# A change to a kernel

A Trainium2 kernel in raw Bass. Each change is traced through the code before it is run; then its result is given, and at the end why.

## The inputs

From the reference program:

~~~python
kernel_name = 'mk_adj_preln_d2_adj_r2_e63b28'
~~~

The reference program's inputs, by name, type and shape:

~~~text
x: float32 [32, 256, 384]
adj: bool [32, 256, 256]
L0_gnn_Wq: float32 [384, 384]
L0_gnn_bq: float32 [384]
L0_gnn_Wk: float32 [384, 384]
L0_gnn_bk: float32 [384]
L0_gnn_Wv: float32 [384, 384]
L0_gnn_bv: float32 [384]
L0_gnn_Wf: float32 [384, 384]
L0_gnn_bf: float32 [384]
L1_gnn_W: float32 [12, 384, 32]
L1_gnn_b: float32 [32]
L1_gnn_w_src: float32 [12, 32, 1]
L1_gnn_w_dst: float32 [12, 32, 1]
L1_gnn_H_w: float32 [384, 384]
L1_gnn_H_b: float32 [384]
~~~

## The kernel

This version passes the check below. Parts that the changes do not touch are left out, as marked.

~~~python
from contextlib import ExitStack
import numpy as np
import concourse.bass as bass
from concourse import mybir
F32, F16, BF16, U8 = mybir.dt.float32, mybir.dt.float16, mybir.dt.bfloat16, mybir.dt.uint8
ALU = mybir.AluOpType
ACT = mybir.ActivationFunctionType
AX_X = mybir.AxisListType.X
RMAX = bass.bass_isa.ReduceOp.max
P = 128
T = 256
H = 384
NT = T // P
NC = H // P
H0, D0 = 6, 64
H1, D1 = 12, 32
BIG = 9.0e15
ALPHA = 0.2
EPS = 1e-5
XS = 1024.0
WS = 16384.0
VS = 2.0 ** -16
# ... lines 23 to 56 stand in the diff
        B SCORE_PROD 0, A NORMP0 0, A NORMP0 1, B MASK1 0, A NORMP0 2, A NORMP0 3, C ELU_BIAS 0, P MASK0 0,
        A NORMP0 4, A NORMP0 5, C OUT_SUM 0, B GATES 0, A RSTD1 0, A NORM1 0, L RSTD0 0, P RES_ROW 0, B SKIP 0,
# ... lines 59 to 65 stand in the diff
    def __init__(self, ref, reg=None):
        self.ref, self.reg = ref, reg
    def back(self, k):
        return Batch(self.ref - k, self.reg)
    def value(self):
        return self.ref if self.reg is None else self.reg * 2 + self.ref
class Count:
    def __init__(self, n_batch, engine, per_step, unit=1):
        self.order, self.per_step, self.unit, self.n = ORDERS[engine], per_step, unit, n_batch
        self.starts = {-2: 0}
        for it in range(-2, n_batch + 3):
            self.starts[it + 1] = self.starts[it] + sum(per_step[s] for ph, s, _ in self.order if self._on(ph, it, s))
        self.per = self.starts[5] - self.starts[4]
    def _on(self, phase, it, step):
        return step in self.per_step and 0 <= it - LAG[phase] < self.n
    def _ahead(self, batch, step, idx):
        assert 0 <= batch.ref < self.n, (step, batch.ref)
        it = batch.ref + next(LAG[ph] for ph, s, i in self.order if (s, i) == (step, idx))
        n = self.starts[it]
        for ph, s, i in self.order:
            if (s, i) == (step, idx):
                return n
            if self._on(ph, it, s):
                n += self.per_step[s]
    def _value(self, batch, n):
        v = n * self.unit
        return v if batch.reg is None else batch.reg * (2 * self.per * self.unit) + v
    def before(self, batch, step, idx=0, less=0):
        return self._value(batch, self._ahead(batch, step, idx) - less)
    def some_before(self, batch, step, idx=0, less=0):
        return self._ahead(batch, step, idx) - less > 0
    def after(self, batch, step, idx=0, k=None):
        return self._value(batch, self._ahead(batch, step, idx) + (self.per_step[step] if k is None else k))
class Jobs(Count):
# ... lines 100 to 105 left out
    def used(self, batch, step, idx):
        return self._ahead(batch, step, idx) >= self.BANKS
    def before(self, batch, step, idx=0):
        v = self._ahead(batch, step, idx) // self.BANKS
        return v if batch.reg is None else batch.reg * (2 * self.per // self.BANKS) + v
    def after(self, batch, step, idx=0):
        return self.before(batch, step, idx) + 1
def build(nc, x, adj, w_all, bq, bk, bv, bf, gat_b, w_src, w_dst, gate_b, out):
    NB = x.shape[0]
# ... lines 115 to 120 left out
    with ExitStack() as ctx:
        def sb(name, shape, dt=F32):
            return ctx.enter_context(nc.sbuf_tensor(name, shape, dt))
        def sem(name):
            return ctx.enter_context(nc.semaphore(name))
# ... lines 126 to 147 left out
        ident = sb("ident", [P, P])
        ident_b = sb("ident_b", [P, P], BF16)
        pick = sb("pick", [P, H1, P], BF16)
        half = sb("half", [P, NT])
        xb = [sb(f"xb{i}", [P, NT, H]) for i in range(2)]
        adj_raw = [sb(f"adj_raw{i}", [P, NT, T], U8) for i in range(2)]
        mask0 = sb("mask0", [P, NT, T])
        mask1 = sb("mask1", [P, NT, T])
        bn = [sb(f"bn{i}", [P, NT, 6]) for i in range(2)]
        mv = [sb(f"mv{i}", [P, NT, 2]) for i in range(2)]
        nmean = sb("nmean", [P, 2, NT])
        veps = sb("veps", [P, 2, NT])
# ... lines 160 to 165 stand in the diff
        y0 = sb("y0", [P, YB, 2, T])
        p0 = sb("p0", [P, 3, 2, T])
        min0 = sb("min0", [P, 6, 2])
        sum0 = sb("sum0", [P, 6, 2])
        rec0 = sb("rec0", [P, 6, 2])
        pT0 = sb("pT0", [P, 2, 2, NT, T])
        c16 = sb("c16", [P, 2, 3, T], F16)
        xc = sb("xc", [P, NT, H])
# ... lines 174 to 180 left out
        nd_parts = sb("nd_parts", [P, NT, 3, H1], BF16)
        ndT = [sb(f"ndT{i}", [P, T], BF16) for i in range(2)]
# ... lines 183 to 216 left out
        s_pool_const = sem("s_pool_const")
# ... lines 218 to 222 left out
        n_job = Jobs(NB)
        s_full = [sem(f"s_job_made{i}") for i in range(Jobs.BANKS)]
        s_done = [sem(f"s_job_taken{i}") for i in range(Jobs.BANKS)]
        s_mask0, n_mask0 = sem("s_mask0"), Count(NB, "POOL", {"MASK0": 1})
        s_mask1, n_mask1 = sem("s_mask1"), Count(NB, "POOL", {"MASK1": 1})
        s_bn, n_bn = sem("s_bn_stats"), Count(NB, "DVE", {"STATS0": 1, "STATS1": 1})
        s_mv, n_mv = sem("s_mean_var"), Count(NB, "DVE", {"STATS0": 1, "AGGREGATE1": 1})
        s_veps, n_veps = sem("s_veps"), Count(NB, "POOL", {"RSTD0": 1, "RSTD1": 1})
        s_rstd, n_rstd = sem("s_rstd"), Count(NB, "POOL", {"RSTD0": 1, "RSTD1": 1})
# ... lines 232 to 239 stand in the diff
        s_rec0, n_np0 = sem("s_reciprocal0"), Count(NB, "DVE", {"NORMP0": 1})
        s_p0 = sem("s_probs0")
        s_t, n_t = sem("s_probs_transposed"), Count(NB, "PE", {"PT0": 1, "PT1": 1})
        s_pT = sem("s_pT_in_sbuf")
        s_xc, n_xc = sem("s_residual_row"), Count(NB, "POOL", {"RES_ROW": 1})
        s_th, n_th = sem("s_tanh_heads"), Count(NB, "ACT", {"HEADS": 1})
        s_prod, n_prod = sem("s_score_products"), Count(NB, "POOL", {"SCORE_PROD": 1})
        s_halves, n_halves = sem("s_score_halves_added"), Count(NB, "POOL", {"SCORE_PROD": 1})
        s_sd, n_sd = sem("s_score_parts"), Count(NB, "DVE", {"SCORE_SUM": 5})
        s_nd, n_nd = sem("s_dst_middle_part"), Count(NB, "DVE", {"SCORE_SUM": 1})
        s_gate_b = sem("s_gate_bias_parts")
        s_hskip, n_hskip = sem("s_skip_h"), Count(NB, "DVE", {"SKIP_H": 1})
        s_gate, n_gate = sem("s_gates"), Count(NB, "POOL", {"GATES": 1})
        s_ungate, n_ungate = sem("s_ungated_h"), Count(NB, "POOL", {"SKIP": 1})
        s_skip, n_skip = sem("s_skip"), Count(NB, "POOL", {"SKIP": 1})
        s_db, n_db = sem("s_dst_rows"), Count(NB, "PE", {"DST": 1})
        s_d5, n_d5 = sem("s_dst_rows_scaled"), Count(NB, "ACT", {"SCALED": 1})
        s_lk, n_lk = sem("s_leaky"), Count(NB, "DVE", {"SCORES1": 2})
        s_y1, n_y1 = sem("s_masked1"), Count(NB, "DVE", {"SCORES1": 1})
        s_e1, n_e1 = sem("s_exp1"), Count(NB, "ACT", {"EXP1": 1})
        s_rec1, n_rec1 = sem("s_reciprocal1"), Count(NB, "DVE", {"RECIP1": 1})
        s_ob, n_ob = sem("s_elu_bias"), Count(NB, "POOL", {"ELU_BIAS": 1})
        s_om, n_om = sem("s_elu_negative"), Count(NB, "ACT", {"ELU_RELU": 1})
        s_oe, n_oe = sem("s_elu_exp"), Count(NB, "ACT", {"ELU_EXP": 1})
        s_fin, n_fin = sem("s_finish"), Count(NB, "DVE", {"FINISH": 1})
        s_sum, n_sum = sem("s_output_rows"), Count(NB, "POOL", {"OUT_SUM": 1})
        s_out, n_out = sem("s_stored"), Count(NB, "SP", {"STORE": 1}, 16)
        def ready(eng, value):
            if isinstance(value, int):
                return value
            if eng.engine not in count_regs:
                count_regs[eng.engine] = [eng.alloc_register(f"count{i}_{eng.engine.name}") for i in range(3)]
            regs = count_regs[eng.engine]
            regs.append(regs.pop(0))
            eng.reg_mov(regs[-1], value)
            return regs[-1]
        count_regs = {}
# ... lines 277 to 282 stand in the diff
        def walk(eng, order, parts, after={}):
            def iteration(it, reg=None):
                for phase, step, idx in order:
                    b = Batch(it - LAG[phase], reg)
                    if step in parts and 0 <= b.ref < NB:
                        parts[step](b, b.ref % 2, idx)
            for n in range(-2, 4):
                iteration(n)
                if n in after:
                    after[n]()
            with eng.Fori(0, LOOP) as j:
                iteration(4, j)
                iteration(5, j)
            for n in range(NB - 2, NB + 3):
                iteration(n)
        block = ctx.enter_context(nc.Block())
        @block.sync
        def _(sp):
# ... lines 301 to 306 left out
            def load_weight(w):
                sp.dma_start(stage[w], w_v[w]).then_inc(s_w[w], 16)
            def load_others():
                for dst, src in small:
                    sp.dma_start(dst, src).then_inc(s_small, 16)
# ... lines 312 to 317 left out
            def load_x(b, par, _):
                x_b = of_batch(x_v, b, "a p t h -> (a p) t h")
                if b.ref >= 2:
                    sp.wait_ge(s_norm0, n_norm0.after(b.back(2), "NORM0"))
                    sp.wait_ge(s_xc, n_xc.after(b.back(2), "RES_ROW"))
                sp.dma_start(xb[par][:], x_b).then_inc(s_x[par], 16)
            def load_adj(b, par, _):
                adj_b = of_batch(adj_v, b, "a p t m -> (a p) t m")
                if b.ref >= 2:
                    used = ready(sp, n_mask1.after(b.back(2), "MASK1"))
# ... lines 328 to 338 stand in the diff
            mm = nc.tensor.matmul
            pe.wait_ge(s_w[WF], 16)
            pe.wait_ge(s_bvw, 1)
            for c in range(NC):
                last = mm(pt_ps[0][:, 0:H], bv_w[:, c, :], stage[WF][:, c, :], start=c == 0, stop=c == NC - 1)
            last.then_inc(s_row, 1)
            pe.wait_ge(s_pool_const, 8)
# ... lines 346 to 348 left out
            def bank_free(b, step, idx, needs=()):
                bank, made, taken, _ = job(b, step, idx)
                wait_taken(b, needs, n_job.bank(b, step, idx))
                if n_job.used(b, step, idx):
                    pe.wait_ge(taken, n_job.before(b, step, idx))
                return bank, made
            def wait_taken(b, needs, but=None):
                last = {n_job.bank(b, step, idx): (step, idx) for step, idx in needs}
# ... lines 357 to 368 stand in the diff
                    mm(bank[:, 0:H], ones_b[:], gate_b3[:], start=True, stop=False)
                    n = 1
                for c in range(NC):
                    for i, j in TERMS:
                        last = mm(bank[:, 0:H], rows[:, i, c, t * P:(t + 1) * P], w16[:, w, j, c, :],
                                  start=n == 0, stop=(c, i, j) == (NC - 1, *TERMS[-1]))
                        n += 1
                return last
# ... lines 377 to 383 stand in the diff
                            last = mm(bank[:, 0:T], w16[:, w, i, c, p * P:(p + 1) * P], h16[0][:, j, c, :],
                                      start=n == 0, stop=n == 3 * NC - 1)
# ... lines 386 to 396 stand in the diff
                to_rows(bank, h16[0], t, WV).then_inc(made, 1)
            def qk(b, par, p):
                wait_taken(b, (("Q", p), ("K", p)))
                if p == 2:
                    pe.wait_ge(s_y0, n_y0.after(b, "SCORES0", 2))
                elif p == 1:
                    if b.ref >= 2:
                        pe.wait_ge(s_y1, n_y1.after(b.back(2), "SCORES1", 11))
                    elif b.ref == 1:
                        pe.wait_ge(s_y0, n_y0.after(b.back(1), "SCORES0", 5))
                    pe.wait_ge(s_y0, n_y0.after(b, "SCORES0", 0))
                elif b.ref >= 2:
                    pe.wait_ge(s_lk, n_lk.after(b.back(2), "SCORES1", 11))
                elif b.ref == 1:
                    pe.wait_ge(s_y0, n_y0.after(b.back(1), "SCORES0", 4))
                for qt in range(NT):
                    for hh in range(2):
                        r = slice(D0 * hh, D0 * (hh + 1))
                        last = mm(unit_ps[(2 * p + hh) % 3][:, qt * T:(qt + 1) * T],
                                  qT[par][r, p, qt * P:(qt + 1) * P], kT[par][r, p, :], start=True, stop=True)
# ... lines 417 to 423 stand in the diff
                    pe.wait_ge(s_y0, n_y0.after(b.back(-1), "SCORES0", c + 3))
                else:
                    pe.wait_ge(s_lk, n_lk.after(b.back(1), "SCORES1", 2 * c + 9))
                for hh in range(2):
                    last = mm(unit_ps[c % 2][:, hh * T:(hh + 1) * T], pick[:, 2 * c + hh, :], ndT[par][:],
                              start=True, stop=True)
                last.then_inc(s_db, 1)
            def transpose_probs(b, step, u, probs):
                if n_t.some_before(b, step, u, 1):
                    pe.wait_ge(s_pT, n_t.before(b, step, u, 1))
# ... lines 434 to 438 left out
            def pt0(b, par, u):
                pe.wait_ge(s_p0, n_np0.after(b, "NORMP0", u))
                transpose_probs(b, "PT0", u, p0)
            def pt1(b, par, u):
                pe.wait_ge(s_e1, n_e1.after(b, "EXP1", u))
                transpose_probs(b, "PT1", u, p1)
            def pv0(b, par, p):
                pe.wait_ge(s_pT, n_t.after(b, "PT0", 2 * p + 1))
                bank, made = bank_free(b, "PV0", p, (("V", 0), ("V", 1)) if p == 0 else ())
                for kt in range(NT):
                    for hh in range(2):
                        h = 2 * p + hh
                        last = mm(bank[D0 * hh:D0 * (hh + 1), 0:T], vv[par][:, kt, h * D0:(h + 1) * D0],
                                  pT0[:, p % 2, hh, kt, :], start=kt == 0, stop=kt == NT - 1)
                last.then_inc(made, 1)
            def out0(b, par, t):
# ... lines 455 to 468 stand in the diff
                if b.ref == 0 and t == 0:
# ... lines 470 to 486 stand in the diff
                for kt in range(NT):
                    for q in range(4):
                        h = 4 * g + q
                        last = mm(bank[D1 * q:D1 * (q + 1), 0:T], hv[par][:, kt, h * D1:(h + 1) * D1],
                                  pT1[:, g % 2, q, kt, :], start=kt == 0, stop=kt == NT - 1,
                                  tile_position=(0, D1 * q))
                last.then_inc(made, 1)
            def out_t(b, par, t):
                bank, made = bank_free(b, "OUT_T", t, [("PV1", g) for g in range(3)] if t == 0 else ())
                for g in range(3):
# ... lines 497 to 504 stand in the diff
        def _(act):
            op = nc.scalar.activation
            def sum_weight(w):
                if w:
# ... lines 509 to 518 left out
            for w in (WQ, WK, WF, WV):
                high_weight(w)
            for w in (WH, WG):
                sum_weight(w)
            def made(b, step, idx=0):
# ... lines 524 to 537 stand in the diff
                    high_weight(WG)
                bank, taken = made(b, "Q", p)
                op(qT[par][:, p, :], bank[:, 0:T], ACT.Identity, bias=bq_c[:, p:p + 1],
                   scale=post_q[:]).then_inc(taken, 1)
            def v(b, par, t):
                bank, taken = made(b, "V", t)
                op(vv[par][:, t, :], bank[:, 0:H], ACT.Copy, scale=VS).then_inc(taken, 1)
            def exp0(b, par, u):
                act.wait_ge(s_y0, n_y0.after(b, "SCORES0", u))
                if n_t.some_before(b, "PT0", u, 2):
                    act.wait_ge(s_t, n_t.before(b, "PT0", u, 2))
# ... lines 549 to 552 left out
            def pt0(b, par, u):
                p, hh = divmod(u, 2)
                act.wait_ge(s_t, n_t.after(b, "PT0", u))
                op(pT0[:, p % 2, hh, :, :].rearrange("p k (t q) -> p t k q", t=NT),
                   pt_ps[u % 2][:].rearrange("p (t k q) -> p t k q", t=NT, k=NT), ACT.Copy).then_inc(s_pT, 1)
            def pv0(b, par, p):
                bank, _ = made(b, "PV0", p)
                op(c16[:, 0, p, :], bank[:, 0:T], ACT.Copy).then_inc(s_hi0, 1)
            def heads(b, par, t):
                bank, taken = made(b, "HEADS", t)
                if t == 0 and b.ref >= 1:
                    act.wait_ge(s_prod, n_prod.after(b.back(1), "SCORE_PROD"))
                op(th[:, t, :], bank[:, 0:H], ACT.Tanh, scale=post[:, WH:WH + 1]).then_inc(s_th, 1)
                op(hv[par][:, t, :], bank[:, 0:H], ACT.Copy, scale=post[:, WH:WH + 1]).then_inc(taken, 1)
            def gate_(b, par, t):
                bank, taken = made(b, "GATE", t)
                if t == 0 and b.ref >= 1:
                    act.wait_ge(s_gate, n_gate.after(b.back(1), "GATES"))
                op(gtanh[:, t, :], bank[:, 0:H], ACT.Tanh, scale=post_g[:]).then_inc(taken, 1)
            def scaled(b, par, c):
                act.wait_ge(s_db, n_db.after(b, "DST", c))
                if n_y1.some_before(b, "SCORES1", 2 * c, 2):
                    act.wait_ge(s_y1, n_y1.before(b, "SCORES1", 2 * c, 2))
                op(dst5[:, c % 2].rearrange("p h t -> p (h t)"), unit_ps[c % 2][:], ACT.Copy,
                   scale=ALPHA).then_inc(s_d5, 1)
            def exp1(b, par, u):
                c, t = divmod(u, 2)
                act.wait_ge(s_y1, n_y1.after(b, "SCORES1", u))
                if n_t.some_before(b, "PT1", u, 2):
                    act.wait_ge(s_t, n_t.before(b, "PT1", u, 2))
                if u == 0 and b.ref >= 1:
                    act.wait_ge(s_rec1, n_rec1.after(b.back(1), "RECIP1"))
# ... lines 585 to 589 left out
            def pt1(b, par, u):
                c, t = divmod(u, 2)
                g, q_ = divmod(2 * c, 4)
                act.wait_ge(s_t, n_t.after(b, "PT1", u))
                op(pT1[:, g % 2, q_:q_ + 2, :, t * P:(t + 1) * P],
                   pt_ps[u % 2][:].rearrange("p (h k q) -> p h k q", h=2, k=NT), ACT.Copy).then_inc(s_pT, 1)
            def elu_relu(b, par, _):
                act.wait_ge(s_ob, n_ob.after(b, "ELU_BIAS"))
                op(o1m[:], o1[:], ACT.Relu, scale=-1.0).then_inc(s_om, 1)
# ... lines 599 to 605 stand in the diff
        def _(dve):
            chain = [0]
            def own(ins):
                chain[0] += 1
                ins.then_inc(s_setup, 1)
                dve.wait_ge(s_setup, chain[0])
            V = nc.vector
# ... lines 613 to 640 left out
            def next_weights():
                low_weight(WF)
                low_weight(WV)
                dve.wait_ge(s_row, 1)
                V.tensor_tensor(out0_row[:], pt_ps[0][:, 0:H], out0_row[:], ALU.add).then_inc(s_rowdone, 1)
            def gate_bias():
# ... lines 647 to 656 left out
                V.tensor_scalar(post_g[:], post[:, WG:WG + 1], 0.5, None, ALU.mult).then_inc(s_gate_b, 1)
            scales(0)
            scales(1)
            def aggregate(b, k, step, idx=0):
                written = ready(dve, n_bn.after(b, step, idx))
                dve.wait_ge(s_pool_const, 8)
# ... lines 663 to 666 left out
            def stats0(b, par, _):
# ... lines 668 to 674 left out
            def stats1(b, par, t):
                _, _, taken, value = job(b, "OUT0", t)
                dve.wait_ge(taken, value)
                V.bn_stats(bn[1][:, t, :], x2[par][:, t, :]).then_inc(s_bn, 1)
            def aggregate1(b, par, _):
                aggregate(b, 1, "STATS1", 1)
            def made(b, step, idx=0):
# ... lines 682 to 707 stand in the diff
                    low_weight(WG)
                    gate_bias()
            def scores0(b, par, u):
                masks = ready(dve, n_mask0.after(b, "MASK0"))
                scores = ready(dve, n_qk.after(b, "QK", u // 2))
                used = ready(dve, n_e0.before(b, "EXP0", u, YB - 1))
                dve.wait_ge(s_pool_const, 8)
# ... lines 715 to 717 left out
                if n_e0.some_before(b, "EXP0", u, YB - 1):
                    dve.wait_ge(s_e0, used)
# ... lines 720 to 724 left out
            def normp0(b, par, u):
                dve.wait_ge(s_e0, n_e0.after(b, "EXP0", u))
                V.reciprocal(rec0[:, u, :], sum0[:, u, :]).then_inc(s_rec0, 1)
            def pv0(b, par, p):
                dve.wait_ge(s_hi0, n_hi0.after(b, "PV0", p))
                bank, _, taken, _ = job(b, "PV0", p)
                V.tensor_tensor(c16[:, 1, p, :], bank[:, 0:T], c16[:, 0, p, :], ALU.subtract).then_inc(taken, 1)
            def out0(b, par, t):
                bank, taken = made(b, "OUT0", t)
                if t == 0:
                    dve.wait_ge(s_xc, n_xc.after(b, "RES_ROW"))
                    if b.ref >= 2:
                        dve.wait_ge(s_skip, n_skip.after(b.back(2), "SKIP"))
                V.scalar_tensor_tensor(x2[par][:, t, :], bank[:, 0:H], post_f[:], xc[:, t, :],
                                       ALU.mult, ALU.add).then_inc(taken, 1)
            def skip_h(b, par, _):
                dve.wait_ge(s_norm1, n_norm1.after(b, "NORM1"))
                if b.ref >= 1:
                    dve.wait_ge(s_ungate, n_ungate.after(b.back(1), "SKIP"))
                V.tensor_scalar(hskip[:], xn[1][:], 0.0, 1.0 / XS, ALU.max, ALU.mult).then_inc(s_hskip, 1)
            def score_sum(b, par, _):
                dve.wait_ge(s_halves, n_halves.after(b, "SCORE_PROD"))
                for i, dst_ in enumerate((s8[par], nd)):
# ... lines 748 to 750 left out
                dve.wait_ge(s_sd, n_sd.after(b, "SCORE_SUM", 0, 2))
                V.tensor_copy(nd_parts[:, :, 0, :], nd[:]).then_inc(s_sd, 1)
                dve.wait_ge(s_sd, n_sd.after(b, "SCORE_SUM", 0, 3))
                V.tensor_tensor(nd_r[:], nd[:], nd_parts[:, :, 0, :], ALU.subtract).then_inc(s_sd, 1)
                dve.wait_ge(s_sd, n_sd.after(b, "SCORE_SUM", 0, 4))
# ... lines 756 to 764 stand in the diff
                    dve.wait_ge(s_mask1, n_mask1.after(b, "MASK1"))
                if t == 0:
                    dve.wait_ge(s_d5, n_d5.after(b, "SCALED", c))
                bank, leaky = unit_ps[c % 2], unit_ps[2]
                if n_e1.some_before(b, "EXP1", u, YB - 1):
                    dve.wait_ge(s_e1, n_e1.before(b, "EXP1", u, YB - 1))
                if u >= 1:
                    dve.wait_ge(s_y1, n_y1.after(b, "SCORES1", u - 1))
                elif b.ref + 1 < NB:
                    dve.wait_ge(s_y0, n_y0.after(b.back(-1), "SCORES0", 5))
                else:
                    dve.wait_ge(s_y1, n_y1.after(b.back(1), "SCORES1", 11))
# ... lines 777 to 781 left out
                for hh in range(2):
                    written = ready(dve, n_lk.after(b, "SCORES1", u, hh + 1))
                    dve.wait_ge(s_pool_const, 8)
# ... lines 785 to 788 left out
            def pv1(b, par, g):
                bank, taken = made(b, "PV1", g)
                V.tensor_copy(oT[:, g, :], bank[:, 0:T]).then_inc(taken, 1)
            def recip1(b, par, _):
                dve.wait_ge(s_e1, n_e1.after(b, "EXP1", 11))
                V.reciprocal(rec1[:].rearrange("p t h -> p (t h)"),
                             sum1[:].rearrange("p t h -> p (t h)")).then_inc(s_rec1, 1)
            def out_t(b, par, t):
                bank, taken = made(b, "OUT_T", t)
                if t == 0:
                    dve.wait_ge(s_rec1, n_rec1.after(b, "RECIP1"))
                V.tensor_tensor(o1[:, t, :].rearrange("p (h e) -> p h e", e=D1),
                                bank[:, 0:H].rearrange("p (h e) -> p h e", e=D1),
                                rec1[:, t, :].unsqueeze(2).broadcast_to([P, H1, D1]), ALU.mult).then_inc(taken, 1)
            def finish(b, par, k):
                if k == 0:
                    dve.wait_ge(s_oe, n_oe.after(b, "ELU_EXP"))
                    V.scalar_tensor_tensor(o1m[:], o1[:], 0.0, o1m[:], ALU.max, ALU.add).then_inc(s_fin, 1)
                else:
                    dve.wait_ge(s_fin, n_fin.after(b, "FINISH", 0))
# ... lines 809 to 817 stand in the diff
        def _(pool):
            G = nc.gpsimd
            G.memset(ident[:], 0.0).then_inc(s_pool_const, 1)
            G.memset(pick[:], 0.0).then_inc(s_pool_const, 1)
            G.memset(ones_b[:], 1.0)
            G.memset(half[:], -0.5).then_inc(s_pool_const, 1)
            pool.wait_ge(s_pool_const, 3)
            G.affine_select(out=ident[:], in_=ident[:], compare_op=ALU.not_equal, fill=1.0, base=0,
                            pattern=[[-1, P]], channel_multiplier=1).then_inc(s_pool_const, 1)
            for i in range(3):
                G.affine_select(out=pick[:], in_=pick[:], compare_op=ALU.not_equal, fill=1.0, base=-H1 * i,
                                pattern=[[-1, H1], [0, P]], channel_multiplier=1).then_inc(s_pool_const, 1)
                pool.wait_ge(s_pool_const, 5 + i)
            def largest_sums(pair):
                at = slice(2 * pair, 2 * pair + 2)
                pool.wait_ge(s_wsum, 2 * pair + 2)
                G.partition_all_reduce(wsum_all[:, at], wsum[:, at], P, RMAX).then_inc(s_wsum_all, 1)
# ... lines 835 to 837 left out
            G.tensor_copy(ident_b[:], ident[:]).then_inc(s_pool_const, 1)
            largest_sums(1)
            def make_mask0(b, par, _):
                here = ready(pool, loaded(b))
                read = ready(pool, n_y0.after(b.back(1), "SCORES0", 5)) if b.ref >= 1 else None
                pool.wait_ge(s_pool_const, 8)
                pool.wait_ge(s_adj[par], here)
                if b.ref >= 1:
                    pool.wait_ge(s_y0, read)
                G.tensor_scalar(mask0[:], adj_raw[par][:], -1.0, -BIG, ALU.add, ALU.mult).then_inc(s_mask0, 1)
            def make_mask1(b, par, _):
                here = ready(pool, loaded(b))
                read = ready(pool, n_y1.after(b.back(1), "SCORES1", 11)) if b.ref >= 1 else None
                pool.wait_ge(s_pool_const, 8)
                pool.wait_ge(s_adj[par], here)
                if b.ref >= 1:
                    pool.wait_ge(s_y1, read)
                G.tensor_scalar(mask1[:], adj_raw[par][:], -1.0, -BIG, ALU.add, ALU.mult).then_inc(s_mask1, 1)
            def make_rstd(k, step, sstep):
                def part(b, par, _):
                    here = ready(pool, n_mv.after(b, sstep))
                    pool.wait_ge(s_pool_const, 8)
                    pool.wait_ge(s_mv, here)
                    G.tensor_scalar(nmean[:, k, :], mv[k][:, :, 0], -1.0, 1.0, ALU.mult, ALU.mult)
                    G.tensor_scalar(veps[:, k, :], mv[k][:, :, 1], EPS, XS ** -2, ALU.add, ALU.mult).then_inc(s_veps, 1)
# ... lines 863 to 896 stand in the diff
                pool.wait_ge(s_rec0, here)
                for hh in range(2):
                    last = G.tensor_scalar(p0[:, u % 3, hh, :], p0[:, u % 3, hh, :], rec0[:, u, hh:hh + 1], 1.0,
                                           ALU.mult, ALU.mult)
                last.then_inc(s_p0, 1)
            def res_row(b, par, _):
# ... lines 903 to 905 left out
                else:
                    for t in range(NT):
                        _, _, taken, value = job(b.back(1), "OUT0", t)
                        pool.wait_ge(taken, value)
                G.tensor_tensor(xc[:], xb[par][:], out0_row[:].unsqueeze(1).broadcast_to([P, NT, H]),
                                ALU.add).then_inc(s_xc, 1)
            def score_prod(b, par, _):
                pool.wait_ge(s_th, n_th.after(b, "HEADS", 1))
                if b.ref >= 1:
                    pool.wait_ge(s_sd, n_sd.after(b.back(1), "SCORE_SUM"))
# ... lines 916 to 923 left out
                G.tensor_tensor(halves[0], halves[0], halves[1], ALU.add).then_inc(s_halves, 1)
            def gates(b, par, _):
                jobs_ = [job(b, "GATE", t) for t in range(NT)]
                tanh = [ready(pool, value) for _, _, _, value in jobs_]
                used = ready(pool, n_fin.after(b.back(2), "FINISH", 1)) if b.ref >= 2 else None
# ... lines 929 to 941 left out
            def elu_bias(b, par, _):
                for t in range(NT):
                    _, _, taken, value = job(b, "OUT_T", t)
# ... lines 945 to 984 left out
~~~

## The check

Each version is built for the chip and then run in the instruction-level simulator with its race detector on. The run must end, and the outputs must be finite and agree with the reference within bounds. A version can fail by a data race, a semaphore race, a deadlock, NaN or inf, wrong values, a read of memory that it has not written, or a refusal by the build. The simulator fills memory that was never written with NaN and refuses most reads of bytes that still belong to an earlier tile.

## Change 1, to the kernel above

~~~diff
--- before.py
+++ after.py
@@ -23,34 +23,34 @@
 WQ, WK, WF, WV, WH, WG = range(6)
 YB = 3
 TERMS = ((0, 0), (0, 1), (1, 0))
-JOBS = {"LN_T0": 1, "Q": 1, "K": 1, "V": 1, "PV0": 1, "OUT0": 1, "LN_T1": 1, "HEADS": 1, "GATE": 1,
+JOBS = {"Q": 1, "K": 1, "V": 1, "PV0": 1, "OUT0": 1, "HEADS": 1, "GATE": 1,
         "DST_T": 1, "PV1": 1, "OUT_T": 1}
 LAG = {"L": -2, "P": -1, "A": 0, "B": 1, "C": 2, "D": 3}
 def steps(text):
     return [(phase, step, int(idx)) for phase, step, idx in (entry.split() for entry in text.split(","))]
 ORDERS = {
     "PE": steps("""
-        C PT1 9, A QK 0, B GATE 0, A QK 1, C PT1 10, C PT1 11, B GATE 1, P LN_T0 0, A PT0 0, C PV1 2, B DST_T 0,
-        A QK 2, A PT0 1, C OUT_T 0, P LN_T0 1, B DST 0, C OUT_T 1, A PT0 2, A PV0 0, B DST 1, P Q 0, A PT0 3,
+        C PT1 9, A QK 0, B GATE 0, A QK 1, C PT1 10, C PT1 11, B GATE 1, A PT0 0, C PV1 2, B DST_T 0, B DST_T 1,
+        A QK 2, A PT0 1, C OUT_T 0, B DST 0, C OUT_T 1, A PT0 2, A PV0 0, B DST 1, P Q 0, A PT0 3,
         P K 0, P K 1, A PT0 4, P Q 1, A PT0 5, A PV0 1, A PV0 2, B DST 2, B PT1 0, B DST 3, B PT1 1, A OUT0 0,
-        B PT1 2, A OUT0 1, B PT1 3, P Q 2, B DST 4, B PT1 4, P V 0, P V 1, B PT1 5, A LN_T1 0, A LN_T1 1, P K 2,
+        B PT1 2, A OUT0 1, B PT1 3, P Q 2, B DST 4, B PT1 4, P V 0, P V 1, B PT1 5, P K 2,
         B PT1 6, B DST 5, A HEADS 0, A HEADS 1, B PT1 7, B PV1 0, B PT1 8, B PV1 1
     """),
     "ACT": steps("""
         C PT1 8, C EXP1 10, C PT1 9, C EXP1 11, A EXP0 0, B GATE 0, A EXP0 1, C PT1 10, C PT1 11, B GATE 1,
-        P LN_T0 0, A EXP0 2, A EXP0 3, A PT0 0, A PT0 1, P LN_T0 1, B SCALED 0, A EXP0 4, A PT0 2, A PV0 0,
+        A EXP0 2, A EXP0 3, A PT0 0, A PT0 1, B SCALED 0, A EXP0 4, A PT0 2, A PV0 0,
         A EXP0 5, B SCALED 1, P Q 0, B EXP1 0, C ELU_RELU 0, A PT0 3, C ELU_EXP 0, A PT0 4, A PT0 5, B EXP1 1,
         A PV0 1, P Q 1, A PV0 2, B SCALED 2, B EXP1 2, B PT1 0, B EXP1 3, B PT1 1, B PT1 2, B SCALED 3,
-        B EXP1 4, B PT1 3, B SCALED 4, B PT1 4, P Q 2, B EXP1 5, P V 0, B EXP1 6, P V 1, A LN_T1 0, A LN_T1 1,
+        B EXP1 4, B PT1 3, B SCALED 4, B PT1 4, P Q 2, B EXP1 5, P V 0, B EXP1 6, P V 1,
         B PT1 5, B EXP1 7, B SCALED 5, B PT1 6, B EXP1 8, A HEADS 0, A HEADS 1, B PT1 7, B EXP1 9
     """),
     "DVE": steps("""
         C SCORES1 10, C SCORES1 11, C PV1 0, A SCORES0 0, C PV1 1, A SCORES0 1, A NORMP0 0, C RECIP1 0,
-        A SCORES0 2, A SCORES0 3, A NORMP0 1, B SCORE_SUM 0, P LN_T0 0, A NORMP0 2, C PV1 2, B DST_T 0,
-        B SKIP_H 0, A SCORES0 4, A NORMP0 3, C OUT_T 0, A SCORES0 5, P LN_T0 1, C OUT_T 1, B SCORES1 0, A PV0 0,
+        A SCORES0 2, A SCORES0 3, A NORMP0 1, B SCORE_SUM 0, A NORMP0 2, C PV1 2, B DST_T 0, B DST_T 1,
+        B SKIP_H 0, A SCORES0 4, A NORMP0 3, C OUT_T 0, A SCORES0 5, C OUT_T 1, B SCORES1 0, A PV0 0,
         A NORMP0 4, B SCORES1 1, A NORMP0 5, P K 0, B SCORES1 2, P K 1, C FINISH 0, B SCORES1 3, A PV0 1,
         A PV0 2, C FINISH 1, B SCORES1 4, A OUT0 0, B SCORES1 5, A OUT0 1, A STATS1 0, A STATS1 1,
-        A AGGREGATE1 0, B SCORES1 6, L STATS0 0, B SCORES1 7, A LN_T1 0, A LN_T1 1, B SCORES1 8, P K 2,
+        A AGGREGATE1 0, B SCORES1 6, L STATS0 0, B SCORES1 7, B SCORES1 8, P K 2,
         B SCORES1 9
     """),
     "POOL": steps("""
@@ -59,7 +59,7 @@
         L NORM0 0
     """),
     "SP": steps("""
-        P LOAD_ADJ 0, L LOAD_X 0, C STORE 0
+        P LOAD_ADJ 0, P PARTS_T 0, L LOAD_X 0, A PARTS_T 1, C STORE 0
     """),
 }
 class Batch:
@@ -160,6 +160,7 @@
         rstd = [sb(f"rstd{i}", [P, NT]) for i in range(2)]
         xn = [sb(f"xn{i}", [P, NT, H]) for i in range(2)]
         h16 = [sb(f"h16_{i}", [P, 2, NC, T], F16) for i in range(2)]
+        hrow = [sb(f"hrow{i}", [P, NT, 2, H], F16) for i in range(2)]
         qT = [sb(f"qT{i}", [P, 3, T]) for i in range(2)]
         kT = [sb(f"kT{i}", [P, 3, T]) for i in range(2)]
         vv = [sb(f"vv{i}", [P, NT, H]) for i in range(2)]
@@ -232,8 +233,11 @@
         s_norm0, n_norm0 = sem("s_normalised0"), Count(NB, "POOL", {"NORM0": 1})
         s_norm1, n_norm1 = sem("s_normalised1"), Count(NB, "POOL", {"NORM1": 1})
         s_q, n_q = sem("s_q_in_sbuf"), Count(NB, "ACT", {"Q": 1})
-        s_hi0, n_hi0 = sem("s_high_part0"), Count(NB, "ACT", {"LN_T0": 1, "PV0": 1})
-        s_hi1, n_hi1 = sem("s_high_part1"), Count(NB, "ACT", {"LN_T1": 1})
+        s_hi0, n_hi0 = sem("s_high_part0"), Count(NB, "ACT", {"PV0": 1})
+        s_hrow, n_hrow = sem("s_high_rows"), Count(NB, "POOL", {"NORM0": 1, "NORM1": 1})
+        s_split, n_split = ([sem(f"s_parts_in_rows{i}") for i in range(2)],
+                            [Count(NB, "POOL", {f"NORM{i}": 1}) for i in range(2)])
+        s_hT = [sem(f"s_parts_transposed{i}") for i in range(2)]
         s_qk, n_qk = sem("s_scores0"), Count(NB, "PE", {"QK": 1})
         s_y0, n_y0 = sem("s_masked0"), Count(NB, "DVE", {"SCORES0": 1})
         s_e0, n_e0 = sem("s_exp0"), Count(NB, "ACT", {"EXP0": 1})
@@ -277,6 +281,12 @@
         def loaded(b):
             v = 16 * (b.ref // 2 + 1)
             return v if b.reg is None else b.reg * 16 + v
+        def transposed(b):
+            v = 16 * NT * (b.ref + 1)
+            return v if b.reg is None else b.reg * (2 * 16 * NT) + v
+        def last_reader(b, k):
+            readers = ((("Q", 2), ("K", 2), ("V", 1)), (("HEADS", 1), ("GATE", 1)))[k]
+            return max(readers, key=lambda reader: n_job._ahead(b, *reader))
         def job(b, step, idx=0):
             i = n_job.bank(b, step, idx)
             return job_ps[i], s_full[i], s_done[i], n_job.after(b, step, idx)
@@ -328,11 +338,24 @@
                     sp.wait_ge(s_pool_const, 8)
                     sp.wait_ge(s_mask1, used)
                 sp.dma_start(adj_raw[par][:], adj_b).then_inc(s_adj[par], 16)
+            def parts_t(b, par, k):
+                done = ready(sp, n_split[k].after(b, f"NORM{k}"))
+                if b.ref >= 1:
+                    _, made, _, value = job(b.back(1), *last_reader(b.back(1), k))
+                    read = ready(sp, value)
+                sp.wait_ge(s_pool_const, 8)
+                sp.wait_ge(s_split[k], done)
+                if b.ref >= 1:
+                    sp.wait_ge(made, read)
+                for t in range(NT):
+                    sp.dma_start_transpose(
+                        h16[k][:, :, :, t * P:(t + 1) * P].rearrange("p j c t -> p (j c) t"),
+                        hrow[k][:, t].rearrange("p j n -> p (j n)")).then_inc(s_hT[k], 16)
             def store(b, par, _):
                 out_b = of_batch(out_v, b, "a p t h -> (a p) t h")
                 sp.wait_ge(s_sum, n_sum.after(b, "OUT_SUM"))
                 sp.dma_start(out_b, y[:]).then_inc(s_out, 16)
-            walk(sp, ORDERS["SP"], {"LOAD_X": load_x, "LOAD_ADJ": load_adj, "STORE": store}, {-2: load_others})
+            walk(sp, ORDERS["SP"], {"LOAD_X": load_x, "LOAD_ADJ": load_adj, "STORE": store, "PARTS_T": parts_t}, {-2: load_others})
             sp.wait_ge(s_out, 16 * NB)
         @block.tensor
         def _(pe):
@@ -357,12 +380,6 @@
                 for bank, (step, idx) in last.items():
                     if bank != but:
                         pe.wait_ge(s_done[bank], n_job.after(b, step, idx))
-            def transpose_norm(bank, src, k):
-                for i, c in enumerate((0, 1) if k == 0 else (2,)):
-                    for t in range(NT):
-                        last = nc.tensor.transpose(bank[:, i * T + t * P:i * T + (t + 1) * P],
-                                                   src[:, t, c * P:(c + 1) * P], ident[:])
-                return last
             def to_rows(bank, rows, t, w, bias=False):
                 n = 0
                 if bias:
@@ -377,7 +394,9 @@
             def to_columns(step, w):
                 def part(b, par, p):
                     first_use(b, p, w)
-                    bank, made = bank_free(b, step, p, (("LN_T0", 0), ("LN_T0", 1)) if (step, p) == ("Q", 0) else ())
+                    if (step, p) == ("Q", 0):
+                        pe.wait_ge(s_hT[0], transposed(b))
+                    bank, made = bank_free(b, step, p)
                     n = 0
                     for c in range(NC):
                         for i, j in TERMS:
@@ -386,11 +405,6 @@
                             n += 1
                     last.then_inc(made, 1)
                 return part
-            def ln_t0(b, par, k):
-                if k == 0:
-                    pe.wait_ge(s_norm0, n_norm0.after(b, "NORM0"))
-                bank, made = bank_free(b, "LN_T0", k)
-                transpose_norm(bank, xn[0], k).then_inc(made, 1)
             def v(b, par, t):
                 first_use(b, t, WV)
                 bank, made = bank_free(b, "V", t)
@@ -417,7 +431,7 @@
                 last.then_inc(s_qk, 1)
             def dst(b, par, c):
                 if c == 0:
-                    wait_taken(b, (("DST_T", 0),))
+                    wait_taken(b, (("DST_T", 0), ("DST_T", 1)))
                 if c >= 2:
                     pe.wait_ge(s_lk, n_lk.after(b, "SCORES1", 2 * c - 3))
                 elif b.ref + 1 < NB:
@@ -455,14 +469,11 @@
                 first_use(b, t, WF)
                 bank, made = bank_free(b, "OUT0", t, [("PV0", p) for p in range(3)] if t == 0 else ())
                 to_rows(bank, c16, t, WF).then_inc(made, 1)
-            def ln_t1(b, par, k):
-                if k == 0:
-                    pe.wait_ge(s_norm1, n_norm1.after(b, "NORM1"))
-                bank, made = bank_free(b, "LN_T1", k)
-                transpose_norm(bank, xn[1], k).then_inc(made, 1)
             def heads(b, par, t):
                 first_use(b, t, WH)
-                bank, made = bank_free(b, "HEADS", t, (("LN_T1", 0), ("LN_T1", 1)) if t == 0 else ())
+                if t == 0:
+                    pe.wait_ge(s_hT[1], transposed(b))
+                bank, made = bank_free(b, "HEADS", t)
                 to_rows(bank, h16[1], t, WH).then_inc(made, 1)
             def gate_proj(b, par, t):
                 first_use(b, t, WG)
@@ -470,17 +481,14 @@
                     pe.wait_ge(s_gate_b, 1)
                 bank, made = bank_free(b, "GATE", t)
                 to_rows(bank, h16[1], t, WG, bias=True).then_inc(made, 1)
-            def dst_t(b, par, _):
-                bank, made, taken, _ = job(b, "DST_T")
-                parts, free = ready(pe, n_sd.after(b, "SCORE_SUM")), ready(pe, n_job.before(b, "DST_T"))
+            def dst_t(b, par, t):
+                bank, made, taken, _ = job(b, "DST_T", t)
+                parts, free = ready(pe, n_sd.after(b, "SCORE_SUM")), ready(pe, n_job.before(b, "DST_T", t))
                 pe.wait_ge(s_pool_const, 8)
                 pe.wait_ge(s_sd, parts)
                 pe.wait_ge(taken, free)
-                view = bank[:].bitcast(BF16)
-                for t in range(NT):
-                    last = nc.tensor.transpose(view[0:3 * H1, t * P:(t + 1) * P],
-                                               nd_parts[:, t].rearrange("p a h -> p (a h)"), ident_b[:])
-                last.then_inc(made, 1)
+                nc.tensor.transpose(bank[:].bitcast(BF16)[0:3 * H1, 0:P],
+                                    nd_parts[:, t].rearrange("p a h -> p (a h)"), ident_b[:]).then_inc(made, 1)
             def pv1(b, par, g):
                 pe.wait_ge(s_pT, n_t.after(b, "PT1", 4 * g + 3))
                 bank, made = bank_free(b, "PV1", g)
@@ -497,8 +505,8 @@
                     last = nc.tensor.transpose(bank[:, g * P:(g + 1) * P], oT[:, g, t * P:(t + 1) * P], ident[:])
                 last.then_inc(made, 1)
             walk(pe, ORDERS["PE"],
-                 {"LN_T0": ln_t0, "Q": to_columns("Q", WQ), "K": to_columns("K", WK), "V": v, "QK": qk,
-                  "PT0": pt0, "PV0": pv0, "OUT0": out0, "LN_T1": ln_t1, "HEADS": heads, "GATE": gate_proj,
+                 {"Q": to_columns("Q", WQ), "K": to_columns("K", WK), "V": v, "QK": qk,
+                  "PT0": pt0, "PV0": pv0, "OUT0": out0, "HEADS": heads, "GATE": gate_proj,
                   "DST_T": dst_t, "DST": dst, "PT1": pt1, "PV1": pv1, "OUT_T": out_t},
                  {-1: lambda: pe.wait_ge(s_rowdone, 1)})
         @block.scalar
@@ -524,14 +532,6 @@
                 bank, full, taken, value = job(b, step, idx)
                 act.wait_ge(full, value)
                 return bank, taken
-            def high_part(bank, h, k):
-                c = slice(0, 2) if k == 0 else slice(2, 3)
-                n = (c.stop - c.start) * T
-                return op(h[:, 0, c, :], bank[:, 0:n].rearrange("p (c t) -> p c t", t=T), ACT.Relu)
-            def ln_t0(b, par, k):
-                high_part(made(b, "LN_T0", k)[0], h16[0], k).then_inc(s_hi0, 1)
-            def ln_t1(b, par, k):
-                high_part(made(b, "LN_T1", k)[0], h16[1], k).then_inc(s_hi1, 1)
             def q(b, par, p):
                 if b.ref == 0 and p == 1:
                     high_weight(WH)
@@ -599,7 +599,7 @@
             def elu_exp(b, par, _):
                 act.wait_ge(s_om, n_om.after(b, "ELU_RELU"))
                 op(o1m[:], o1m[:], ACT.Exp, scale=-1.0).then_inc(s_oe, 1)
-            walk(act, ORDERS["ACT"], {"LN_T0": ln_t0, "Q": q, "V": v, "EXP0": exp0, "PT0": pt0, "PV0": pv0, "LN_T1": ln_t1,
+            walk(act, ORDERS["ACT"], {"Q": q, "V": v, "EXP0": exp0, "PT0": pt0, "PV0": pv0,
                        "HEADS": heads, "GATE": gate_, "SCALED": scaled, "EXP1": exp1, "PT1": pt1,
                        "ELU_RELU": elu_relu, "ELU_EXP": elu_exp})
         @block.vector
@@ -682,26 +682,12 @@
                 bank, full, taken, value = job(b, step, idx)
                 dve.wait_ge(full, value)
                 return bank, taken
-            def low_part(b, step, h, k):
-                bank, _, taken, _ = job(b, step, k)
-                c = slice(0, 2) if k == 0 else slice(2, 3)
-                n = (c.stop - c.start) * T
-                V.scalar_tensor_tensor(h[:, 1, c, :].rearrange("p c t -> p (c t)"), bank[:, 0:n], 0.0,
-                                       h[:, 0, c, :].rearrange("p c t -> p (c t)"),
-                                       ALU.max, ALU.subtract).then_inc(taken, 1)
-            def ln_t0(b, par, k):
-                dve.wait_ge(s_hi0, n_hi0.after(b, "LN_T0", k))
-                low_part(b, "LN_T0", h16[0], k)
-                if b.ref == 0 and k == 1:
-                    next_weights()
-            def ln_t1(b, par, k):
-                dve.wait_ge(s_hi1, n_hi1.after(b, "LN_T1", k))
-                low_part(b, "LN_T1", h16[1], k)
             def k_(b, par, p):
                 bank, taken = made(b, "K", p)
                 V.tensor_scalar(kT[par][:, p, :], bank[:, 0:T], post[:, WK:WK + 1], bk_c[:, p:p + 1],
                                 ALU.mult, ALU.add).then_inc(taken, 1)
                 if b.ref == 0 and p == 0:
+                    next_weights()
                     scales(WH // 2)
                 if b.ref == 0 and p == 1:
                     low_weight(WH)
@@ -756,9 +742,10 @@
                 V.tensor_copy(nd_parts[:, :, 1, :], nd_r[:]).then_inc(s_nd, 1)
                 dve.wait_ge(s_nd, n_nd.after(b, "SCORE_SUM"))
                 V.tensor_tensor(nd_parts[:, :, 2, :], nd_r[:], nd_parts[:, :, 1, :], ALU.subtract).then_inc(s_sd, 1)
-            def dst_t(b, par, _):
-                bank, taken = made(b, "DST_T")
-                V.tensor_copy(ndT[par][0:3 * H1, :], bank[:].bitcast(BF16)[0:3 * H1, 0:T]).then_inc(taken, 1)
+            def dst_t(b, par, t):
+                bank, taken = made(b, "DST_T", t)
+                V.tensor_copy(ndT[par][0:3 * H1, t * P:(t + 1) * P],
+                              bank[:].bitcast(BF16)[0:3 * H1, 0:P]).then_inc(taken, 1)
             def leaky1(b, par, u):
                 c, t = divmod(u, 2)
                 if u == 0:
@@ -809,9 +796,9 @@
                     if b.ref >= 1:
                         dve.wait_ge(s_out, n_out.after(b.back(1), "STORE"))
                     V.scalar_tensor_tensor(y[:], o1m[:], -1.0, gate[par][:], ALU.add, ALU.mult).then_inc(s_fin, 1)
-            walk(dve, ORDERS["DVE"], {"STATS0": stats0, "LN_T0": ln_t0,
+            walk(dve, ORDERS["DVE"], {"STATS0": stats0,
                        "K": k_, "SCORES0": scores0, "NORMP0": normp0, "PV0": pv0, "OUT0": out0,
-                       "STATS1": stats1, "AGGREGATE1": aggregate1, "LN_T1": ln_t1,
+                       "STATS1": stats1, "AGGREGATE1": aggregate1,
                        "SCORE_SUM": score_sum, "DST_T": dst_t, "SCORES1": leaky1,
                        "PV1": pv1, "RECIP1": recip1, "OUT_T": out_t, "FINISH": finish, "SKIP_H": skip_h})
         @block.gpsimd
@@ -863,34 +850,41 @@
                     pool.wait_ge(s_veps, n_veps.after(b, step))
                     G.tensor_tensor(rstd[k][:], veps[:, k, :], half[:], ALU.pow).then_inc(s_rstd, 1)
                 return part
+            def rows_in_parts(b, k, s_norm, n_norm, step):
+                normal = ready(pool, n_norm.after(b, step))
+                pool.wait_ge(s_pool_const, 8)
+                pool.wait_ge(s_norm, normal)
+                G.tensor_scalar(hrow[k][:, :, 0, :], xn[k][:], 0.0, 1.0, ALU.max, ALU.mult).then_inc(s_hrow, 1)
+                high = ready(pool, n_hrow.after(b, step))
+                pool.wait_ge(s_pool_const, 8)
+                pool.wait_ge(s_hrow, high)
+                G.scalar_tensor_tensor(hrow[k][:, :, 1, :], xn[k][:], 0.0, hrow[k][:, :, 0, :],
+                                       ALU.max, ALU.subtract).then_inc(s_split[k], 1)
             def norm0(b, par, _):
                 here = ready(pool, n_rstd.after(b, "RSTD0"))
-                if b.ref >= 1:
-                    _, made, _, value = job(b.back(1), "LN_T0", 1)
-                    used = ready(pool, value)
                 pool.wait_ge(s_pool_const, 8)
                 pool.wait_ge(s_rstd, here)
                 if b.ref >= 1:
-                    pool.wait_ge(made, used)
+                    pool.wait_ge(s_hT[0], transposed(b.back(1)))
                 for t in range(NT):
                     last = G.tensor_scalar(xn[0][:, t, :], xb[par][:, t, :], nmean[:, 0, t:t + 1],
                                            rstd[0][:, t:t + 1], ALU.add, ALU.mult)
                 last.then_inc(s_norm0, 1)
+                rows_in_parts(b, 0, s_norm0, n_norm0, "NORM0")
             def norm1(b, par, _):
                 here = ready(pool, n_rstd.after(b, "RSTD1"))
                 if b.ref >= 1:
-                    _, made, _, value = job(b.back(1), "LN_T1", 1)
-                    used = ready(pool, value)
                     kept = ready(pool, n_hskip.after(b.back(1), "SKIP_H"))
                 pool.wait_ge(s_pool_const, 8)
                 pool.wait_ge(s_rstd, here)
                 if b.ref >= 1:
-                    pool.wait_ge(made, used)
+                    pool.wait_ge(s_hT[1], transposed(b.back(1)))
                     pool.wait_ge(s_hskip, kept)
                 for t in range(NT):
                     last = G.tensor_scalar(xn[1][:, t, :], x2[par][:, t, :], nmean[:, 1, t:t + 1],
                                            rstd[1][:, t:t + 1], ALU.add, ALU.mult)
                 last.then_inc(s_norm1, 1)
+                rows_in_parts(b, 1, s_norm1, n_norm1, "NORM1")
             def normp0(b, par, u):
                 here = ready(pool, n_np0.after(b, "NORMP0", u))
                 pool.wait_ge(s_pool_const, 8)
~~~

### Trace

1. Hunks in order.
- `JOBS`/`ORDERS`: LN_T0 and LN_T1 leave PE, ACT and DVE; DST_T becomes two jobs; SP gains `P PARTS_T 0` and `A PARTS_T 1`.
- New `hrow[0..1]`, [P, NT, 2, H] fp16.
- Semaphores: `s_hi0` counts PV0 only; `s_hi1` goes; `s_hrow`, `s_split[k]`, `s_hT[k]` arrive.
- Helpers `transposed` and `last_reader`.
- SP `parts_t`: two DMA transposes per batch and k, `hrow[k]` to `h16[k]`.
- PE: transposes removed; Q 0 and HEADS 0 wait on `s_hT`; `dst_t` per t; `dst` needs both.
- ACT `high_part` and DVE `low_part` removed; `next_weights()` moves to K 0 of batch 0; DVE `dst_t` per t.
- Pool: `rows_in_parts` added; `norm0`/`norm1` wait on `s_hT` instead of an LN_T job.

2. Do the bank counts still repeat in the loop? Jobs per iteration were 27; minus 4 plus 1 is 24. `before` divides by `BANKS`, whose value is not printed. PSUM has 8 banks: three `unit_ps`, two `pt_ps`, so three for jobs fits. 2*24/3 = 16 exactly, and 24 is a multiple of 3, so the bank of each job repeats. Splitting DST_T is what preserves this.

3. Job order on PE, numbered: GATE0 0, GATE1 1, PV1-2 2, DST_T0 3, DST_T1 4, OUT_T0 5, OUT_T1 6, PV0-0 7, Q0 8, K0 9, K1 10, Q1 11, PV0-1 12, PV0-2 13, OUT0-0 14, OUT0-1 15, Q2 16, V0 17, V1 18, K2 19, HEADS 20 and 21, PV1-0 22, PV1-1 23. Each waits for the job three earlier to be taken. Is any such wait circular?
- OUT_T1 needs DST_T0 taken: DVE takes it right after PV1 2, before anything PE issues later.
- K1 needs PV0-0 taken: DVE first does SCORES1 0, which needs DST 0 and SCORES0 5, both fed by earlier PE work.
- PV0-2 needs K1: DVE does SCORES1 2 first, needing DST 1, which PE issued before Q0.
- V0 needs OUT0-0 taken: SCORES1 4 precedes it and needs DST 2, issued earlier.
- PV1-0 needs K2 taken: SCORES1 8 needs DST 4, issued before.
- PV1-1 needs HEADS0 taken: ACT does EXP1 8 first, fed by SCORES1 8.

No cycle appears.

4. Can SP's in-order waits deadlock? At iteration `it` SP does LOAD_ADJ(it+1), PARTS_T0(it+1), LOAD_X(it+2), PARTS_T1(it), STORE(it-2). PARTS_T0(it+1) needs NORM0(it+1), done by Pool at the end of iteration it-1, and K2 of batch `it`, done by PE in it-1. LOAD_X stands before PARTS_T1, so STATS0(it+2) does not wait on NORM1(it). PARTS_T1(it) needs NORM1(it) and GATE 1 of batch it-1, which PE issues early in `it`. FINISH 1(it-2) needs only STORE(it-3). LOAD_ADJ waits for MASK1(it-1), early on Pool in `it`. First trip: it=-2 loads x of batch 0 and the small operands; at -1 PARTS_T0(0) waits only for NORM0(0), issued by Pool at -2. It closes.

5. Does a consumer ever see a partial DMA count? Each batch adds 2*16 = 32 to `s_hT[k]`; `transposed(b)` is 32*(ref+1), plus 64 per loop trip of two batches. Batch 0 waits 32, batch 1 waits 64, and batch 4 with register 3 (that is, batch 10) waits 192+160 = 352 = 32*11. The Trainium skill's DMA page warns that two DMAs in flight on one semaphore make intermediate counts meaningless. Here the wait is for everything issued: batch b+1 issues only after the last reader of batch b, which itself follows the wait for batch b's full 32.

6. Overwrite of `h16`. For k=0, `last_reader` picks K 2 (position 19, after Q 2 and V 1). For k=1 it picks GATE 1, an iteration later than HEADS. `job(...)` yields `s_full` as `made`, incremented by that job's last matmul; the Trainium skill's TensorE page states that matmuls complete in program order, so all earlier readers are done.

7. Overwrite of `hrow` and `xn`. `norm0` waits `transposed(b.back(1))` before writing `xn[0]`, so the DMAs have finished with `hrow[0]`. Inside, the high write waits `s_norm`, the subtract waits `s_hrow`, and the DMA waits `s_split[k]`. `s_hrow` counts NORM0 and NORM1 along the same Pool order. `xn[1]` is also read by SKIP_H, and `norm1` still waits `s_hskip`. `xb` is protected through `s_norm0` and `s_xc`, as LOAD_X shows.

8. Does the transpose put elements in place? Source `hrow[k][:, t]` is [128, 768], column j*384 + c*128 + p. The destination merges j (step 768) and c (step 256) into six blocks of step 256, 128 columns at t*128. So block j*3+c receives exactly part j of chunk c, which `h16[0][:, j, c, :]` reads. fp16, 128 partitions, offsets 0 or 256 bytes, SBUF target, issued from SP: these meet the Trainium skill's DMA transpose constraints. Both k share the SP stream, so the two-stream corruption does not arise.

9. Values: high is relu(xn) in fp16, low is relu(xn) minus high; the same numbers as before, made before the transpose. Is `G.scalar_tensor_tensor` on Pool legal? All operands are in SBUF; no printed rule refuses it, and the Trainium skill does not say more. That remains a residual doubt.

10. `next_weights()` in K 0 of batch 0 precedes `low_weight(WH)` at K 1, so the order WF, WV, WH, WG holds. V 0 needs WV later on PE than K 0; Q0, K0, K1 do not need it. `s_rowdone` still arrives within iteration -1, before PE's wait after it and before PT0 touches `pt_ps[0]`. Pool's RES_ROW(0) can wait on it without feeding K 0. The bodies of `first_use` and `low_weight` are left out.

11. DST_T: both halves write distinct columns of `ndT[par]`; `dst` waits for both taken, which are adjacent jobs in different banks. `nd_parts` is next written by SCORE_SUM after DVE has waited for both jobs made.

12. `hrow` adds 6 KiB per partition; the total cannot be formed from the printed lines, and growth is small.

13. The riskiest new access is the DMA write into `h16[k]` over the previous batch's rows, closed by `sp.wait_ge(made, read)` on the last reader. No fault follows from a printed line; what remains is doubt about builder acceptance of the Pool instruction and the 3-D transpose form. The forecast is a pass.

Verdict before the run: it passes the check (chance of passing: 79 in 100).

### Result

The version was refused by the build.

~~~text
ValueError: I-7320: Engine Pool is invalid for TensorScalarPtr instruction. Must be DVE. A scalar_tensor_tensor runs only on the Vector engine (DVE), and the compiler refuses the program. Use nc.vector.scalar_tensor_tensor
  line 300, in walk: iteration(n)
  line 298, in iteration: parts[step](b, b.ref % 2, idx)
  line 873, in norm0: rows_in_parts(b, 0, s_norm0, n_norm0, "NORM0")
  line 861, in rows_in_parts: G.scalar_tensor_tensor(hrow[k][:, :, 1, :], xn[k][:], 0.0, hrow[k][:, :, 0, :],
~~~

## Trying a fix

The build refuses an instruction on Pool: the message names TensorScalarPtr, says the engine must be DVE, and points to `G.scalar_tensor_tensor(hrow[k][:, :, 1, :], ...)`, reached from `norm0` at line 873. `norm1` calls the same helper. The change brought this line in with `rows_in_parts`; step 9 left its legality open. The other printed `scalar_tensor_tensor` calls are on `V`. A repair that keeps the split on Pool must form max(xn, 0) minus the high part from forms Pool accepts. A bare subtract is wrong for negative `xn`, so `xn[k]` has to be clipped in fp32 first. Clipping in place suits its other printed reader, `skip_h`, which clips at 0 anyway, provided that it waits for the clipped rows. Hence two increments of `s_norm` per batch. Moving the subtract to DVE would need a new place in its order.

~~~diff
--- before.py
+++ after.py
@@ -231,6 +231,6 @@
         s_veps, n_veps = sem("s_veps"), Count(NB, "POOL", {"RSTD0": 1, "RSTD1": 1})
         s_rstd, n_rstd = sem("s_rstd"), Count(NB, "POOL", {"RSTD0": 1, "RSTD1": 1})
-        s_norm0, n_norm0 = sem("s_normalised0"), Count(NB, "POOL", {"NORM0": 1})
-        s_norm1, n_norm1 = sem("s_normalised1"), Count(NB, "POOL", {"NORM1": 1})
+        s_norm0, n_norm0 = sem("s_normalised0"), Count(NB, "POOL", {"NORM0": 2})
+        s_norm1, n_norm1 = sem("s_normalised1"), Count(NB, "POOL", {"NORM1": 2})
         s_q, n_q = sem("s_q_in_sbuf"), Count(NB, "ACT", {"Q": 1})
         s_hi0, n_hi0 = sem("s_high_part0"), Count(NB, "ACT", {"PV0": 1})
@@ -852,13 +852,17 @@
                 return part
             def rows_in_parts(b, k, s_norm, n_norm, step):
-                normal = ready(pool, n_norm.after(b, step))
+                normal = ready(pool, n_norm.after(b, step, 0, 1))
                 pool.wait_ge(s_pool_const, 8)
                 pool.wait_ge(s_norm, normal)
+                G.tensor_scalar(xn[k][:], xn[k][:], 0.0, 1.0, ALU.max, ALU.mult).then_inc(s_norm, 1)
+                clipped = ready(pool, n_norm.after(b, step))
+                pool.wait_ge(s_pool_const, 8)
+                pool.wait_ge(s_norm, clipped)
                 G.tensor_scalar(hrow[k][:, :, 0, :], xn[k][:], 0.0, 1.0, ALU.max, ALU.mult).then_inc(s_hrow, 1)
                 high = ready(pool, n_hrow.after(b, step))
                 pool.wait_ge(s_pool_const, 8)
                 pool.wait_ge(s_hrow, high)
-                G.scalar_tensor_tensor(hrow[k][:, :, 1, :], xn[k][:], 0.0, hrow[k][:, :, 0, :],
-                                       ALU.max, ALU.subtract).then_inc(s_split[k], 1)
+                G.tensor_tensor(hrow[k][:, :, 1, :], xn[k][:], hrow[k][:, :, 0, :],
+                                ALU.subtract).then_inc(s_split[k], 1)
             def norm0(b, par, _):
                 here = ready(pool, n_rstd.after(b, "RSTD0"))
~~~

Pool now uses only `tensor_scalar` and `tensor_tensor`, both already used there. The first wait counts 2b+1 and the second 2b+2; `load_x` and `skip_h` take the full count through `after`, so neither reads early. No space is added. Risks are the mixed fp32 and fp16 inputs of the subtract, a left-out reader of unclipped `xn`, and a fault in the three-dimensional transpose that the refusal hid. The last weighs most. Chance of passing: 66 in 100.

The patched version passed the check.

The pass confirms that Pool accepts the `tensor_scalar` and `tensor_tensor` forms and that clipping `xn[k]` in place keeps the values within bounds; the patched version was not run on a chip. Part of the code is left out, so that no other reader needs the unclipped `xn[k]` rests on this pass and not on printed lines. The sentence "Pool now uses only `tensor_scalar` and `tensor_tensor`" holds for `rows_in_parts` alone: elsewhere Pool also issues, for example, `memset` and `affine_select`. The patch cures the fault. It keeps the split on Pool at the price of one more instruction and one more wait on `s_norm` per batch and k, with the `s_pool_const` wait that stands before it. It gives up the unclipped rows, and `skip_h` now waits for the clip.

## Why change 1 failed

The deciding rule comes from the build's message: a `scalar_tensor_tensor` runs only on the Vector engine. Before the change this was met, because `low_part` issued the operation as `V.scalar_tensor_tensor`, and Pool did no part of the split. A subtract of two tensors is a different instruction, which Pool accepts; the maximum with 0 then has to be taken by an instruction of its own.

On a chip. The build refuses this version, so no program exists and nothing reaches a chip.

The trace in hindsight. Step 9 went wrong: "All operands are in SBUF; no printed rule refuses it". It tested the operands' memory and took acceptance by the engine from the absence of a rule. The printed code gave a warning: each printed `scalar_tensor_tensor` that the change keeps is issued through `V`, while the kept elementwise arithmetic printed for Pool uses `G.tensor_scalar` and `G.tensor_tensor`. That pattern makes a refusal likely; the rule itself appears only in the message. Step 13 named "builder acceptance of the Pool instruction" as a doubt and still forecast a pass. Its other doubt, the 3-D transpose form, did not come true: the patched version keeps that form and passes.

The job positions 0 to 23 in step 3 and the counts of 32 and 352 in step 5 recount correctly.

To carry over. When a change moves an instruction to another engine, check that this engine accepts that instruction, apart from its operands' memory. An operation that the passing code issues only on DVE, `scalar_tensor_tensor` here, is a warning when it turns up on Pool.
